# A change to a kernel

A Trainium2 kernel in Tile for eight cores. Each change is traced through the code before it is run; then its result is given, and at the end why.

## The inputs

From the reference program:

~~~python
kernel_name = 'mk_seq_postln_d1_jaxref_r4_d4c86f'
_drawn_inputs = setup_float32
def setup_float32(seed: int=0):
    np.random.seed(seed)
    _w = jnp.asarray
    def _L0_attn_setup():
        import jax, jax.numpy as jnp
        import numpy as np
        B, T, D = (2, 512, 1024)
        H = 32
        HKV = 1
        HD = D // H
        key = jax.random.key(0)
        ks = jax.random.split(key, 9)
        s = lambda fan_in: 1.0 / np.sqrt(fan_in)
        return {'x': jax.random.normal(ks[0], (B, T, D), dtype=jnp.float32), 'wq_w': jax.random.normal(ks[1], (H * HD, D), dtype=jnp.float32) * s(D), 'wq_b': jax.random.normal(ks[2], (H * HD,), dtype=jnp.float32) * 0.02, 'wk_w': jax.random.normal(ks[3], (HKV * HD, D), dtype=jnp.float32) * s(D), 'wk_b': jax.random.normal(ks[4], (HKV * HD,), dtype=jnp.float32) * 0.02, 'wv_w': jax.random.normal(ks[5], (HKV * HD, D), dtype=jnp.float32) * s(D), 'wv_b': jax.random.normal(ks[6], (HKV * HD,), dtype=jnp.float32) * 0.02, 'wo_w': jax.random.normal(ks[7], (D, H * HD), dtype=jnp.float32) * s(H * HD), 'wo_b': jax.random.normal(ks[8], (D,), dtype=jnp.float32) * 0.02}
    _L0_attn_in = _L0_attn_setup()
    def _L0_ffn_setup():
        import jax, jax.numpy as jnp
        import numpy as np
        FP8_MAX = 448.0
        EPS = 1e-12
        key = jax.random.key(0)
        kx, kw = jax.random.split(key)
        x = jax.random.normal(kx, (8, 512, 1024), dtype=jnp.float32)
        weight = jax.random.normal(kw, (1024, 1024), dtype=jnp.float32) * 0.02
        return {'x': x, 'weight': weight}
    _L0_ffn_in = _L0_ffn_setup()
    _d = {'L0_attn_x': _L0_attn_in['x'], 'L0_attn_wq_w': _L0_attn_in['wq_w'], 'L0_attn_wq_b': _L0_attn_in['wq_b'], 'L0_attn_wk_w': _L0_attn_in['wk_w'], 'L0_attn_wk_b': _L0_attn_in['wk_b'], 'L0_attn_wv_w': _L0_attn_in['wv_w'], 'L0_attn_wv_b': _L0_attn_in['wv_b'], 'L0_attn_wo_w': _L0_attn_in['wo_w'], 'L0_attn_wo_b': _L0_attn_in['wo_b'], 'L0_ffn_weight': _L0_ffn_in['weight']}
    _x0 = _d['L0_attn_x']
    _d['L0_attn_x'] = jax.random.normal(jax.random.fold_in(jax.random.key(0), 1), (2, 2048, 1024), dtype=_x0.dtype)
    del _x0
    return _d
def setup_float32(seed=0):
    import zlib
    import numpy as np
    out = dict(_drawn_inputs(seed))
    spreads = {}
    factors = {'L0_attn_wq_b': 31.818, 'L0_attn_wk_b': 64.0, 'L0_attn_wo_b': 3.015}
    for name, (base, spread) in spreads.items():
        noise = np.random.default_rng([zlib.crc32(name.encode()), seed]).standard_normal(out[name].shape)
        drawn = base * np.exp(spread * noise) if base else spread * noise
        out[name] = jnp.asarray(drawn.astype(out[name].dtype))
    for name, factor in factors.items():
        out[name] = (out[name] * factor).astype(out[name].dtype)
    return out
def setup_inputs():
    return {k: jnp.asarray(v).astype(jnp.bfloat16) for k, v in setup_float32(0).items()}
~~~

## The kernel

This version passes the check below.

~~~python
from concourse import bass, mybir
from concourse.libnrt import PhysicalAddress, get_dma_mask_from_physical
from concourse.replica_groups import logical_to_physical_core_id
BF = mybir.dt.bfloat16
F32 = mybir.dt.float32
ACTF = mybir.ActivationFunctionType
ALU = mybir.AluOpType
ENG = mybir.EngineType
AX = mybir.AxisListType
D, H, HD, NT = 1024, 32, 32, 512
EPS = 1e-5
PE_NS = 1 / 1.95
TILES = [3, 1, 0, 2]
ALL8 = [list(range(8))]
def input_shard_spec():
    eight = ("core_a", "core_b", "hbm")
    return {"L0_attn_x": ("core_a", None, None),
            "L0_attn_wo_w": (None, eight)}
def kernel(tc, ins, outs):
    nc = tc.nc
    PSUM = bass.MemoryType.PSUM
    with tc.tile_pool(name="const", bufs=1) as cp, \
         tc.tile_pool(name="pt", bufs=5) as ptp, \
         tc.tile_pool(name="work", bufs=2) as wp, \
         tc.tile_pool(name="ps_s", bufs=2, space=PSUM) as ps_s, \
         tc.tile_pool(name="ps_a", bufs=1, space=PSUM) as ps_a, \
         tc.tile_pool(name="ps_m", bufs=1, space=PSUM) as ps_m, \
         tc.manual_schedule(engines={ENG.PE, ENG.Activation, ENG.DVE, ENG.Pool, ENG.SP}):
        body(tc, nc, ins, outs[0], cp, ptp, wp, ps_s, ps_a, ps_m)
def body(tc, nc, ins, out, cp, ptp, wp, ps_s, ps_a, ps_m):
    startup = tc.tile_pool(name="startup", bufs=1)
    sp = startup.__enter__()
    x = ins["L0_attn_x"]
    wq, bq = ins["L0_attn_wq_w"], ins["L0_attn_wq_b"]
    wk, bk = ins["L0_attn_wk_w"], ins["L0_attn_wk_b"]
    wv, bv = ins["L0_attn_wv_w"], ins["L0_attn_wv_b"]
    wo, bo = ins["L0_attn_wo_w"], ins["L0_attn_wo_b"]
    wf = ins["L0_ffn_weight"]
    def after(dma, dep, why):
        tc.add_manual_dep(dma.ins, dep.ins.name,
                          mybir.DependencyInfo(mybir.DependencyClass.Sync, mybir.DependencyReason.DATA), reason=why)
    pid_s = nc.sync.partition_id()
    c_s = nc.sync.snap(pid_s % 4)
    wkvn = sp.tile([64, D], BF, name="wkvn")
    nc.scalar.dma_start(out=wkvn[0:32, :], in_=wk[:, :])
    nc.scalar.dma_start(out=wkvn[32:64, :], in_=wv[:, :])
    xr = x[0].rearrange("(j c) d -> c j d", c=4)
    xnat = sp.tile([128, 4, D], BF, name="xnat")
    for a in range(4):
        nc.sync.dma_start(out=xnat[:, a, :],
                          in_=xr[bass.ds(c_s, 1), a * 128:(a + 1) * 128, :].rearrange("o j d -> (o j) d"))
    wqn = sp.tile([128, 3, D], BF, name="wqn")
    nc.sync.dma_start(out=wqn[:, 0:2, :], in_=wq[0:256, :].rearrange("(h p) d -> p h d", p=128))
    nc.sync.dma_start(out=wqn[:, 2, :], in_=wq[bass.ds(pid_s * 128, 128), :])
    bnat = sp.tile([32, 128], BF, name="bnat")
    ident = cp.tile([128, 128], BF, name="ident")
    ones = cp.tile([128, 512], BF, name="ones")
    nc.vector.memset(ones[:], 1.0)
    nc.vector.memset(ident[:], 1.0)
    nc.vector.memset(bnat[:], 0.0)
    row = lambda b: b[:].rearrange("(o p) -> o p", o=1)
    nc.scalar.dma_start(out=bnat[16:17, 0:32], in_=row(bk))
    nc.scalar.dma_start(out=bnat[16:17, 32:64], in_=row(bv))
    nc.scalar.dma_start(out=bnat[0:8, :], in_=bq[:].rearrange("(h p) -> h p", p=128))
    nc.scalar.dma_start(out=bnat[8:16, :], in_=bo[:].rearrange("(h p) -> h p", p=128))
    nc.scalar.preload_act_table_set("natural_log_exp_and_others")
    nc.gpsimd.affine_select(out=ident[:], in_=ident[:], pattern=[[-1, 128]], compare_op=ALU.is_equal,
                            fill=0.0, base=0, channel_multiplier=1)
    m4 = sp.tile([32, 4, 128], BF, name="m4")
    nc.vector.memset(m4[:], 1.0)
    nc.gpsimd.affine_select(out=m4[:].rearrange("j c (e i) -> j c e i", e=4),
                            in_=m4[:].rearrange("j c (e i) -> j c e i", e=4),
                            pattern=[[1, 4], [-1, 4], [-4, 32]], compare_op=ALU.is_ge,
                            fill=0.0, base=0, channel_multiplier=4)
    pd = [cp.tile([128, 4, 4, 4, 128], BF, name=f"pd{i}") for i in range(2)]
    def zero_pd(eng, i):
        for e in range(1, 4):
            eng.memset(pd[i][:, e, :, :, 0:32 * e], 0.0)
    zero_pd(nc.gpsimd, 0)
    pid_v = nc.vector.partition_id()
    c_v = nc.vector.snap(pid_v % 4)
    b_v = nc.vector.snap(pid_v // 4)
    msel = sp.tile([32, 128], BF, name="msel")
    nc.vector.tensor_copy(msel[:], m4[:, bass.ds(c_v, 1), :].rearrange("j o p -> j (o p)"))
    warm = ps_s.tile([128, 512], F32, name="warm", tag="s")
    def warmup(n):
        for i in range(n):
            nc.tensor.matmul(warm[:], ones[:, 0:128], ones[:], start=True, stop=True)
    warmup(8)
    wkvT = sp.tile([128, 8, 64], BF, name="wkvT")
    biasT = cp.tile([128, 32], F32, name="biasT")
    mask = cp.tile([128, 32], BF, name="mask")
    pt = ps_a.tile([128, 8, 64], BF, name="tpa", tag="a")
    for d in range(8):
        nc.tensor.transpose(pt[:, d, :], wkvn[:, d * 128:(d + 1) * 128], ident[0:64, 0:64])
    nc.vector.tensor_copy(wkvT[:], pt[:])
    warmup(4)
    xT = sp.tile([128, 8, NT], BF, name="xT")
    kvl = sp.tile([64, NT], BF, name="kvl")
    pkv = ps_m.tile([64, 512], F32, name="pkv", tag="m")
    tps = []
    def kv_mm(a):
        cs = slice(a * 128, (a + 1) * 128)
        for d in range(8):
            nc.tensor.matmul(pkv[:, cs], wkvT[:, d, :], xT[:, d, cs], start=(d == 0), stop=(d == 7))
    tp1 = ps_s.tile([128, 3, 8, 128], BF, name="tp", tag="s")
    tp2 = None
    for a in range(4):
        if a == 3:
            tp2 = ps_s.tile([128, 3, 8, 128], BF, name="tp2", tag="s")
        pt = tp1[:, a, :, :] if a < 3 else tp2[:, 0, :, :]
        for d in range(8):
            nc.tensor.transpose(pt[:, d, :], xnat[:, a, d * 128:(d + 1) * 128], ident[:])
        cs = slice(a * 128, (a + 1) * 128)
        nc.vector.tensor_copy(xT[:, 0:5, cs], pt[:, 0:5, :])
        nc.scalar.copy(xT[:, 5:8, cs], pt[:, 5:8, :])
        if a:
            kv_mm(a - 1)
        else:
            warmup(4)
        if a == 3:
            pt = ps_a.tile([128, 64], BF, name="tpb", tag="a")
            nc.tensor.transpose(pt[:, 0:32], bnat[:], ident[0:32, 0:32])
            nc.tensor.transpose(pt[:, 32:64], msel[:], ident[0:32, 0:32])
            nc.vector.tensor_copy(biasT[:], pt[:, 0:32])
            nc.vector.tensor_copy(mask[:], pt[:, 32:64])
    kv_mm(3)
    kv_evac = nc.vector.tensor_scalar(kvl[:], pkv[:], biasT[0:64, 16:17], None, op0=ALU.add)
    wqTl = sp.tile([128, 3, 8, 128], BF, name="wqTl")
    tq = [ps_a.tile([128, 8, 128], BF, name="tpq", tag="a")[:], tp2[:, 1, :, :], tp2[:, 2, :, :]]
    for k in (0, 2, 1):
        for d in range(8):
            nc.tensor.transpose(tq[k][:, d, :], wqn[:, k, d * 128:(d + 1) * 128], ident[:])
        (nc.scalar.copy if k == 1 else nc.vector.tensor_copy)(wqTl[:, k, :, :], tq[k])
    wqT = sp.tile([128, 8, 8, 128], BF, name="wqT")
    kva = sp.tile([64, 8, NT], BF, name="kva")
    with tc.collective(replica_groups=ALL8, shared_outs=[wqT[:], kva[:]], sems=2) as cc:
        s0, s1 = cc.sems
        i0 = cc.remote_dma_broadcast_einops(kva[:], kvl[:], remote_sem=s0, repeat="R p f -> S p R f")
        i1 = cc.remote_dma_broadcast_einops(wqT[:].rearrange("p r d h -> p r (d h)"),
                                            wqTl[:, 2, :, :].rearrange("p d h -> p (d h)"),
                                            remote_sem=s1, repeat="R p f -> S p R f")
        cc.wait_inc(s0, i0, acquire=[kva[:]])
        cc.wait_inc(s1, i1, acquire=[wqT[:]])
    qT = cp.tile([128, 8, NT], BF, name="qT")
    xbT = cp.tile([128, 8, NT], BF, name="xbT")
    kT = cp.tile([128, 16, 4, 32], BF, name="kT")
    vT = sp.tile([32, 16, 4, 32], BF, name="vT")
    vv = cp.tile([128, 16, 33], BF, name="vv")
    nc.vector.memset(vv[:, :, 32:33], 1.0)
    def pieces(mms, per, hold):
        out_, cur, cols, first = [], [], 0, True
        for i, (c, f) in enumerate(mms):
            cur.append(f)
            cols += c
            if cols >= per or i == len(mms) - 1:
                lastp = i == len(mms) - 1
                out_.append((cols * PE_NS, first, hold if lastp else 0, (lambda fs=cur: [f() for f in fs])))
                cur, cols, first = [], 0, False
        return out_
    def run(items):
        for it in items:
            it[3]()
    tail = [None]
    def mtile(shape, dtype, name):
        if tail[0] is None:
            return ps_m.tile(shape, dtype, name=name, tag="m")
        tail[0] += 1
        return (ps_m, ps_s, ps_s)[tail[0] % 3].tile(shape, dtype, name=name, tag="mss"[tail[0] % 3])
    def wq_l(h, d):
        return wqTl[:, h, d, :] if h < 2 else wqT[:, h, d, :]
    def qa_items(h0, nh, alt=False):
        st = {}
        cs = slice(TILES[0] * 128, TILES[0] * 128 + 128)
        def mm(k, d):
            if k == 0 and d == 0:
                st["pq"] = ps_a.tile([128, nh, 128], F32, name="pq", tag="a") if alt else mtile([128, nh, 128], F32, "pq")
            nc.tensor.matmul(st["pq"][:, k, :], wq_l(h0 + k, d), xT[:, d, cs], start=(d == 0), stop=(d == 7))
            if k == nh - 1 and d == 7:
                nc.vector.tensor_tensor(qT[:, h0:h0 + nh, cs], st["pq"][:],
                                        biasT[:, h0:h0 + nh].unsqueeze(2).to_broadcast([128, nh, 128]), op=ALU.add)
        return pieces([(128, lambda k=k, d=d: mm(k, d)) for k in range(nh) for d in range(8)], 512, 600)
    def qb_items(h):
        st = {}
        lo, hi = (0, 384) if TILES[0] == 3 else (128, 512)
        def mm(d):
            if d == 0:
                st["pq"] = mtile([128, 384], F32, "pq")
            nc.tensor.matmul(st["pq"][:], wq_l(h, d), xT[:, d, lo:hi], start=(d == 0), stop=(d == 7))
            if d == 7:
                nc.vector.tensor_scalar(qT[:, h, lo:hi], st["pq"][:], biasT[:, h:h + 1], None, op0=ALU.add)
        return pieces([(384, lambda d=d: mm(d)) for d in range(8)], 384, 600)
    woT = cp.tile([128, 8, D], BF, name="woT")
    def wo_items():
        st = {}
        def tr(d):
            if d == 0:
                st["p"] = mtile([128, 8, 128], BF, "tpo")
            nc.tensor.transpose(st["p"][:, d, :], won[:, d, :], ident[:])
            if d == 7:
                woS = sp.tile([128, D], BF, name="woS")
                woC = sp.tile([128, D], BF, name="woC")
                sm = sp.tile([128, 2], F32, name="wsum")
                nc.vector.tensor_copy(woS[:], st["p"][:].rearrange("p d h -> p (d h)"))
                nc.vector.reduce_sum(sm[:, 0:1], woS[:], axis=AX.X)
                nc.vector.tensor_scalar(sm[:, 1:2], sm[:, 0:1], 1.0 / D, None, op0=ALU.mult)
                nc.vector.tensor_scalar(woC[:], woS[:], sm[:, 1:2], None, op0=ALU.subtract)
                with tc.collective(replica_groups=ALL8, shared_outs=[woT[:]], sems=1) as cc:
                    (recv,) = cc.sems
                    inc = cc.remote_dma_broadcast_einops(woT[:], woC[:], remote_sem=recv, repeat="R p f -> S p R f")
                    cc.wait_inc(recv, inc, acquire=[woT[:]])
        return pieces([(128, lambda d=d: tr(d)) for d in range(8)], 512, 900)
    def xmean_pre(eng=None):
        for o in range(8):
            nc.gpsimd.tensor_scalar(xbT[:, o, :], xT[:, o, :], biasT[:, 8 + o:9 + o], None, op0=ALU.add)
        xs = sp.tile([128, NT], F32, name="xs")
        nc.gpsimd.tensor_tensor(xs[:], xbT[:, 0, :], xbT[:, 1, :], op=ALU.add)
        for o in range(2, 8):
            nc.gpsimd.tensor_tensor(xs[:], xs[:], xbT[:, o, :], op=ALU.add)
        xs16 = sp.tile([128, 2, NT], BF, name="xs16")
        nc.gpsimd.tensor_copy(xs16[:, 0, :], xs[:])
        nc.gpsimd.tensor_tensor(xs16[:, 1, :], xs[:], xs16[:, 0, :], op=ALU.subtract)
        return xs16
    def xmean_items():
        def f():
            p = mtile([128, 512], F32, "pk")
            for k in range(2):
                nc.tensor.matmul(p[:], ones[:, 0:128], xs16[:, k, :], start=(k == 0), stop=(k == 1))
            xm = sp.tile([128, NT], BF, name="xm")
            nc.vector.tensor_scalar(xm[:], p[:], 1.0 / D, None, op0=ALU.mult)
            for o in range(8):
                nc.gpsimd.tensor_tensor(xbT[:, o, :], xbT[:, o, :], xm[:], op=ALU.subtract)
        return [(525.0, True, 900, f)]
    delayed = []
    now = [0]
    def delay(n, f):
        delayed.append((now[0] + n, f))
    def post_items(t, A):
        last = t == TILES[-1]
        qs = slice(t * 128, (t + 1) * 128)
        st = {}
        hsplit = 6 if last else 8
        def tr(h):
            if h == 0:
                st["AT"] = wp.tile([128, 8, 128], BF, name="AT", tag="AT")
            if h in (0, hsplit):
                st["h0"] = h
                st["p"] = mtile([128, 8, 128], BF, "tpt")
            nc.tensor.transpose(st["p"][:, h - st["h0"], :], A[:, h * 128:(h + 1) * 128], ident[:])
            if h in (hsplit - 1, 7):
                nc.vector.tensor_copy(st["AT"][:, st["h0"]:h + 1, :], st["p"][:, 0:h + 1 - st["h0"], :])
        def wom(ob, k, h, h0, h1):
            o = ob * 4 + k
            if k == 0 and h == h0:
                st["p"] = mtile([128, 4, 128], F32, "pk")
                if ob == 0 and h1 == 8:
                    st["hT"] = wp.tile([128, 8, 128], BF, name="hT", tag="hT")
                    st["hs"] = wp.tile([128, 8, 128], BF, name="hs", tag="hs")
            nc.tensor.matmul(st["p"][:, k, :], woT[:, h, o * 128:(o + 1) * 128], st["AT"][:, h, :],
                             start=(h == h0), stop=(h == h1 - 1))
            if k == 3 and h == h1 - 1:
                os = slice(ob * 4, ob * 4 + 4)
                if h1 < 8:
                    if ob == 0:
                        st["hP"] = cp.tile([128, 8, 128], F32, name="hP")
                    nc.vector.tensor_tensor(st["hP"][:, os, :], st["p"][:], xbT[:, os, qs], op=ALU.add)
                    return
                hT, hs = st["hT"], st["hs"]
                nc.vector.tensor_tensor(hT[:, os, :], st["p"][:], st["hP"][:, os, :] if last else xbT[:, os, qs],
                                        op=ALU.add)
                if last:
                    nc.scalar.activation(hs[:, os, :], hT[:, os, :], ACTF.Square)
                else:
                    nc.gpsimd.tensor_tensor(hs[:, os, :], hT[:, os, :], hT[:, os, :], op=ALU.mult)
        def half(n, i):
            hT = st["hT"]
            if i == 0:
                st["p%d" % n] = mtile([128, 512], F32, "pk")
                if n == 0:
                    if not last:
                        st["u"] = wp.tile([128, D], F32, name="u", tag="u")
                    st["bs"] = wp.tile([128, 2, 6], F32, name="bs", tag="bs")
                    st["s"] = wp.tile([128, 8], F32, name="sm", tag="sm")
            p = st["p%d" % n]
            if i < 8:
                nc.tensor.matmul(p[:], hT[:, i, :], wfn[:, i, n * 512:(n + 1) * 512],
                                 start=(i == 0), stop=False, skip_group_check=True)
            else:
                d = i - 8
                nc.tensor.matmul(p[:, d * 128:(d + 1) * 128], hT[:, 4 * n + d, :], ident[:],
                                 start=False, stop=(d == 3), skip_group_check=True)
            if i == 11:
                if last:
                    nc.vector.bn_stats(st["bs"][:, n, :], p[:])
                else:
                    us = st["u"][:, n * 512:(n + 1) * 512]
                    nc.vector.tensor_copy(us, p[:])
                    nc.vector.bn_stats(st["bs"][:, n, :], us)
        def stats():
            ps = mtile([128, 1], F32, "pst")
            for d in range(8):
                nc.tensor.matmul(ps[:], st["hs"][:, d, :], ones[:, 0:1], start=(d == 0), stop=(d == 7))
            nc.vector.tensor_scalar(st["s"][:, 0:1], ps[:], 1.0 / D, EPS, op0=ALU.mult, op1=ALU.add)
        def fin():
            s = st["s"]
            mv = wp.tile([128, 2], F32, name="mv", tag="mv")
            nc.vector.bn_aggr(mv[:], st["bs"][:])
            nc.vector.scalar_tensor_tensor(s[:, 1:2], s[:, 0:1], EPS, mv[:, 1:2], op0=ALU.mult, op1=ALU.add)
            def act():
                nc.scalar.activation(s[:, 2:3], s[:, 1:2], ACTF.Ln)
                nc.scalar.activation(s[:, 3:4], s[:, 2:3], ACTF.Exp, scale=-0.5)
                y = wp.tile([128, D], BF, name="y", tag="y")
                if last:
                    nc.vector.scalar_tensor_tensor(s[:, 4:5], mv[:, 0:1], -1.0, s[:, 3:4], op0=ALU.mult, op1=ALU.mult)
                    nc.vector.tensor_scalar(y[:, 0:512], st["p0"][:], mv[:, 0:1], s[:, 3:4],
                                            op0=ALU.subtract, op1=ALU.mult)
                    nc.scalar.activation(y[:, 512:1024], st["p1"][:], ACTF.Identity, bias=s[:, 4:5], scale=s[:, 3:4])
                    send(y, t * 128, 2)
                else:
                    nc.vector.tensor_scalar(y[:], st["u"][:], mv[:, 0:1], s[:, 3:4], op0=ALU.subtract, op1=ALU.mult)
                    send(y, t * 128, 1)
            delay(0 if last else 2, act)
        trs = lambda h0, h1: pieces([(128, lambda h=h: tr(h)) for h in range(h0, h1)], 512, 600)
        wos = lambda ob, h0, h1: pieces([(128, lambda k=k, h=h: wom(ob, k, h, h0, h1)) for k in range(4)
                                         for h in range(h0, h1)], 512, 700)
        ffn = lambda n: pieces([(512 if i < 8 else 128, lambda i=i: half(n, i)) for i in range(12)], 512, 1300)
        if last:
            early = trs(0, 6) + wos(0, 0, 6) + wos(1, 0, 6)
            order = [(0, 0, 4), (1, 0, 4), (0, 4, 12), (1, 4, 12)]
            ff = [(0.0, False, 0, lambda n=n, a=a, b=b: [half(n, i) for i in range(a, b)]) for n, a, b in order]
            return early, trs(6, 8) + wos(0, 6, 8) + wos(1, 6, 8) + ff + [(0.0, False, 0, stats), (0.0, False, 0, fin)]
        return [], (trs(0, 8) + wos(0, 0, 8) + wos(1, 0, 8) + ffn(0) + [(8 * 25.0, True, 400, stats)] + ffn(1)
                    + [(0.0, False, 0, fin)])
    sender = {}
    def open_sends():
        late = sender["pool"] = tc.tile_pool(name="late", bufs=1)
        lp = late.__enter__()
        land = []
        for i, t in enumerate(TILES):
            if i < 2:
                land.append(nc.dram_tensor(f"land{i}", [8, 128, D], BF)[:].rearrange("r p d -> p r d"))
            else:
                land.append(lp.tile([128, 8, D], BF, name=f"ya{i}")[:])
        sender["land"] = land
        sender["cm"] = tc.collective(replica_groups=ALL8, shared_outs=land, sems=len(TILES) + 1)
        sender["cc"] = sender["cm"].__enter__()
        sender["n"] = 0
        sender["sem"] = 0
    def close_sends():
        sender["cm"].__exit__(None, None, None)
        sender["pool"].__exit__(None, None, None)
    def send(y, j0, parts):
        if not sender:
            startup.__exit__(None, None, None)
            open_sends()
        cc, i = sender["cc"], sender["n"]
        sender["n"] += 1
        w = D // parts
        land = [(sender["land"][i][:, :, k * w:(k + 1) * w], y[:, k * w:(k + 1) * w]) for k in range(parts)]
        sems = [cc.sems[sender["sem"] + k] for k in range(parts)]
        sender["sem"] += parts
        for arm in tc.SwitchCoreId([ENG.Pool]):
            rank = arm.logical % 8
            phys = [logical_to_physical_core_id(arm.logical - rank + r, arm.node_id_4, trn_type="TRN2")
                    for r in range(8)]
            masks = [get_dma_mask_from_physical(phys[r], phys[0]) for r in range(8)]
            if rank:
                to = PhysicalAddress.from_phys(phys[0], node_id=arm.node_id_4)
                for (ya, yy), recv in zip(land, sems):
                    cc.remote_dma(ya[:, rank, :], yy, remote_sem=recv, pid=to.pnc, routing_id=to.rid,
                                  dma_engine_mask=masks[rank])
            else:
                if i == 0:
                    cc.wait_entry_barrier(synchronizes=[land[0][0]])
                for (ya, _), recv in zip(land, sems):
                    cc.wait_inc(recv, sum(bin(m).count("1") for m in masks[1:]), acquire=[ya])
        with tc.If(pid_s == 0):
            o = [out[b].rearrange("(j c) d -> j c d", c=4)[j0:j0 + 128, :, :] for b in range(2)]
            for k, (ya, yy) in enumerate(land):
                nc.sync.dma_start(out=o[0][:, 0:1, k * w:(k + 1) * w], in_=yy.unsqueeze(1))
            for k, (ya, yy) in enumerate(land):
                nc.sync.dma_start(out=o[0][:, 1:4, k * w:(k + 1) * w], in_=ya[:, 1:4, :])
                nc.sync.dma_start(out=o[1][:, :, k * w:(k + 1) * w], in_=ya[:, 4:8, :])
    def spread(dst, p0, n0, n1):
        src = kva[p0:p0 + 32, bass.ds(b_v * 4, 4), n0 * 32:n1 * 32].rearrange("p e (n i) -> p n e i", i=32)
        return nc.vector.tensor_copy(dst[:, n0:n1, :, :], src)
    spreads = [spread(kT[32 * g:32 * g + 32], 0, 0, 2) for g in range(4)]
    first_spread = spreads[0]
    run(qa_items(0, 2))
    for g in range(4):
        spread(kT[32 * g:32 * g + 32], 0, 2, 16)
    spread(vT[:], 32, 0, 16)
    wfn = cp.tile([128, 8, D], BF, name="wfn")
    won = sp.tile([128, 8, 128], BF, name="won")
    dma = nc.sync.dma_start(out=won[:], in_=wo[:, :].rearrange("(k p) c -> p k c", p=128))
    after(dma, first_spread, "let the exchanges go first")
    for i in range(4):
        nc.sync.dma_start(out=wfn[:, 2 * i:2 * i + 2, :],
                          in_=wf[256 * i:256 * (i + 1), :].rearrange("(k p) n -> p k n", p=128))
    zero_pd(nc.gpsimd, 1)
    xs16 = xmean_pre()
    units = []
    avgroups = []
    def full_units(t, o):
        ids = []
        for m in range(2 * t):
            ids.append([])
            for g in range(4):
                ids[-1].append(len(units))
                units.append(dict(kind=("f",), t=t, g=g, w=512, hg=2 * o + 1,
                                  mm=[(2 * m + k, 2 * o, 2, t * 128, 128, k * 256) for k in range(2)]))
        return ids
    pdn = [0]
    def diag_units(t, pr):
        buf = pdn[0] % 2
        pdn[0] += 1
        ids = {}
        for e, parts in ((0, ((0, 0),)), (1, ((1, 0),)), (2, ((2, 0), (3, 256)))):
            for g in range(4):
                for ee, _ in parts:
                    ids.setdefault(ee, []).append(len(units))
                units.append(dict(kind=("d", e, buf, pr, t), t=t, g=g, w=[512, 384, 384][e], hg=4 * pr + 3,
                                  parts=parts,
                                  mm=[(4 * t + ee, 4 * pr, 4, t * 128 + 32 * ee, 128 - 32 * ee, off)
                                      for ee, off in parts]))
        return buf, ids
    for t in TILES:
        for pr in range(2):
            o = 2 * pr
            f0 = full_units(t, o)
            buf, dg = diag_units(t, pr)
            f1 = full_units(t, o + 1)
            for oo, fu in ((o, f0), (o + 1, f1)):
                seq = []
                df = [("d", e, buf, dg[e]) for e in range(4)]
                ff = [("f", m, fu[m]) for m in range(2 * t)]
                seq = ff + df if oo == o else df + ff
                for i, q in enumerate(seq):
                    avgroups.append(dict(t=t, o=oo, q=q, first=i == 0, last=i == len(seq) - 1,
                                         need=max(q[-1])))
    triples = [list(range(i, min(i + 3, len(units)))) for i in range(0, len(units), 3)]
    def emit_s(tr):
        s = ps_s.tile([128, 3, 512], F32, name="s", tag="s")
        for k in range(2):
            for si, ui in enumerate(tr):
                U = units[ui]
                if k < len(U["mm"]):
                    kb, h0, nh, q0, w, off = U["mm"][k]
                    g = U["g"]
                    nc.tensor.matmul(s[:, si, off:off + nh * w], kT[32 * g:32 * g + 32, kb, :, :].rearrange("p c i -> p (c i)"),
                                     qT[32 * g:32 * g + 32, h0:h0 + nh, q0:q0 + w], start=True, stop=True)
        return s
    SC = float(HD) ** -0.5
    masks = []
    def emit_exp(tr, s):
        p = None
        ns = 0.0
        i = 0
        while i < len(tr):
            U = units[tr[i]]
            j = i
            while j < len(tr) and units[tr[j]]["kind"] == U["kind"]:
                j += 1
            if U["kind"][0] == "f":
                if p is None:
                    p = ptp.tile([128, 3, 512], BF, name="p", tag="p")
                nc.scalar.activation(p[:, i:j, :], s[:, i:j, :], ACTF.Exp, scale=SC)
                for a in range(i, j):
                    units[tr[a]]["loc"] = (p, a)
                ns += (j - i) * 512 / 1.2 + 51
            else:
                buf = U["kind"][2]
                g0 = U["g"]
                for ee, off in U["parts"]:
                    w = 128 - 32 * ee
                    dst = pd[buf][:, ee, g0:g0 + j - i, :, :]
                    nc.scalar.activation(dst[:, :, :, 32 * ee:128],
                                         s[:, i:j, off:off + 4 * w].rearrange("p n (h q) -> p n h q", h=4),
                                         ACTF.Exp, scale=SC)
                    dm = dst[:, :, :, 32 * ee:32 * ee + 32].rearrange("p n h q -> p (n h) q")
                    masks.append((dm, 4 * (j - i)))
                    ns += (j - i) * 4 * w / 1.2 + 51
            i = j
        return ns
    avt = {}
    At = {}
    posts = {}
    def emit_av(G):
        t, o = G["t"], G["o"]
        if G["first"]:
            avt[0] = ps_a.tile([128, 8, 33], F32, name="av", tag="a")
            if o == 0:
                At[t] = wp.tile([128, D], BF, name="A", tag="A")
        a = avt[0]
        q = G["q"]
        lst = []
        if q[0] == "f":
            for k in range(2):
                for g in range(4):
                    p, sl = units[q[2][g]]["loc"]
                    for hl in range(2):
                        lst.append((hl * 4 + g, 2 * q[1] + k, p[:, sl, (k * 2 + hl) * 128:(k * 2 + hl) * 128 + 128]))
        else:
            e, buf = q[1], q[2]
            for g in range(4):
                for hl in range(2):
                    lst.append((hl * 4 + g, 4 * t + e, pd[buf][:, e, g, (o % 2) * 2 + hl, :]))
        for i, (h, kb, lhs) in enumerate(lst):
            nc.tensor.matmul(a[:, h, :], lhs, vv[:, kb, :], start=G["first"] and i == 0, stop=G["last"],
                             skip_group_check=True)
        if G["last"]:
            rc = wp.tile([128, 8], F32, name="rc", tag="rc")
            nc.vector.reciprocal(rc[:], a[:, :, 32])
            nc.vector.tensor_tensor(At[t][:, o * 256:(o + 1) * 256].rearrange("p (h e) -> p h e", e=32), a[:, :, 0:32],
                                    rc[:].unsqueeze(2).to_broadcast([128, 8, 32]), op=ALU.mult)
            if o == 2:
                posts[t] = post_items(t, At[t])
                fill.extend(posts[t][0])
            if o == 3:
                fill.extend(posts[t][1])
        return len(lst) * 25.0
    fill = []
    qdone = {TILES[0]: 1}
    def qmark(t, h):
        def f():
            qdone[t] = h
        return (0.0, False, 0, f)
    fill.extend(qa_items(2, 2) + [qmark(TILES[0], 3)] + qa_items(4, 4) + [qmark(TILES[0], 7)])
    fill.extend(wo_items())
    for h in range(8):
        fill.extend(qb_items(h) + [qmark(-1, h)])
        if h == 2:
            fill.extend(xmean_items())
    clk = dict(pe=0.0, dve=0.0, misc=0.0, av=0.0)
    def on_dve(ready, cost):
        clk["dve"] = max(clk["dve"], ready) + cost
        return clk["dve"]
    def do_fill(it):
        c, need, hold, f = it
        if need:
            clk["pe"] = max(clk["pe"], clk["misc"])
        f()
        clk["pe"] += c
        if hold:
            clk["misc"] = on_dve(clk["pe"] + 250, min(hold, 650)) + 100
            clk["dve"] += max(0, hold - 650)
    def need_q(tr):
        for u in tr:
            t, h = units[u]["t"], units[u]["hg"]
            while qdone.get(t if t == TILES[0] else -1, -1) < h:
                do_fill(fill.pop(0))
    N = len(triples)
    stiles = {0: emit_s(triples[0]), 1: emit_s(triples[1])}
    pv = ps_m.tile([128, 16, 32], BF, name="pv", tag="m")
    for n in range(16):
        nc.tensor.transpose(pv[:, n, :], vT[:, n, :, :].rearrange("p c i -> p (c i)"), ident[0:32, 0:32])
    nc.vector.tensor_copy(vv[:, :, 0:32], pv[:])
    act_end = 500.0
    sready = {0: 0.0, 1: 400.0}
    clk["pe"] = 1800.0
    avq = list(avgroups)
    tof = {}
    pready = {}
    def av_start(G):
        if any(u not in pready for u in G["q"][-1]):
            return None
        r = max(pready[u] for u in G["q"][-1])
        return max(r, clk["av"]) if G["first"] else r
    def do_av():
        G = avq.pop(0)
        clk["pe"] = max(clk["pe"], av_start(G))
        clk["pe"] += emit_av(G)
        if G["last"]:
            clk["av"] = on_dve(clk["pe"] + 250, 500) + 100
    for t in range(N):
        now[0] = t
        tr = triples[t]
        for u in tr:
            tof[u] = t
        if any(units[u]["kind"][0] == "f" for u in tr):
            while len({tof[u] for G in avq if G["q"][0] == "f" for u in G["q"][-1] if u in tof and tof[u] != t}) >= 5:
                do_av()
        act_end = max(act_end, sready[t] + 230) + emit_exp(tr, stiles.pop(t))
        for f in [f for k, f in delayed if k <= t]:
            f()
        delayed[:] = [(k, f) for k, f in delayed if k > t]
        limit = act_end + 750
        while True:
            G = avq[0] if avq else None
            st = av_start(G) if G else None
            late = st is not None and min(G["q"][-1]) <= (triples[t - 2][-1] if t >= 2 else -1)
            can_av = st is not None and st <= clk["pe"] + 60 and clk["pe"] + 400 <= limit
            can_fill = bool(fill) and not (fill[0][1] and clk["misc"] > clk["pe"] + 60) and clk["pe"] + fill[0][0] <= limit
            if can_av and (late or not can_fill):
                do_av()
            elif can_fill:
                do_fill(fill.pop(0))
            else:
                nxt = [v for v in (st, clk["misc"] if fill else None) if v is not None and clk["pe"] < v < act_end - 300]
                if not nxt:
                    break
                clk["pe"] = min(nxt)
        done = act_end + 200
        for dm, n in masks:
            nc.vector.tensor_tensor(dm, dm, mask[:].unsqueeze(1).to_broadcast([128, n, 32]), op=ALU.mult)
            done = on_dve(act_end + 150, 70 + n * 17) + 100
        masks.clear()
        for u in tr:
            pready[u] = done
        if t + 2 < N:
            need_q(triples[t + 2])
            clk["pe"] = max(clk["pe"], act_end + 150) + 108
            stiles[t + 2] = emit_s(triples[t + 2])
            clk["pe"] += 263
            sready[t + 2] = clk["pe"]
            clk["pe"] += 108
    while avq:
        emit_av(avq.pop(0))
    tail[0] = 0
    while fill or delayed:
        if fill:
            fill.pop(0)[3]()
        now[0] += 1
        for f in [f for k, f in delayed if k <= now[0]]:
            f()
        delayed[:] = [(k, f) for k, f in delayed if k > now[0]]
    close_sends()
~~~

## The check

Each version is built for the chip and then run in the instruction-level simulator with its race detector on. The run must end, and the outputs must be finite and agree with the reference within bounds. A version can fail by a data race, a semaphore race, a deadlock, NaN or inf, wrong values, a read of memory that it has not written, or a refusal by the build. The simulator fills memory that was never written with NaN and refuses most reads of bytes that still belong to an earlier tile. Tile gives a tile its slot at its first write; tiles of one tag take their slots in the order in which the code first writes them, while other ready work may be reordered; a deadlock over slots is found when the kernel is built.

## Change 1, to the kernel above

~~~diff
--- before.py
+++ after.py
@@ -12,6 +12,8 @@
 PE_NS = 1 / 1.95
 TILES = [3, 1, 0, 2]
 ALL8 = [list(range(8))]
+NEG = -1e30
+SAFE_SCORE = 60.0
 def input_shard_spec():
     eight = ("core_a", "core_b", "hbm")
     return {"L0_attn_x": ("core_a", None, None),
@@ -54,7 +56,12 @@
     nc.sync.dma_start(out=wqn[:, 2, :], in_=wq[bass.ds(pid_s * 128, 128), :])
     bnat = sp.tile([32, 128], BF, name="bnat")
     ident = cp.tile([128, 128], BF, name="ident")
-    ones = cp.tile([128, 512], BF, name="ones")
+    hsel = cp.tile([128, 4], BF, name="hsel")
+    nrm = cp.tile([128, 16], F32, name="nrm")
+    nc.vector.memset(hsel[:], 0.0)
+    for g in range(4):
+        nc.vector.memset(hsel[32 * g:32 * g + 32, g:g + 1], 1.0)
+    ones = cp.tile([128, 128], BF, name="ones")
     nc.vector.memset(ones[:], 1.0)
     nc.vector.memset(ident[:], 1.0)
     nc.vector.memset(bnat[:], 0.0)
@@ -85,7 +92,8 @@
     warm = ps_s.tile([128, 512], F32, name="warm", tag="s")
     def warmup(n):
         for i in range(n):
-            nc.tensor.matmul(warm[:], ones[:, 0:128], ones[:], start=True, stop=True)
+            for k in range(4):
+                nc.tensor.matmul(warm[:, k * 128:(k + 1) * 128], ones[:], ones[:], start=True, stop=True)
     warmup(8)
     wkvT = sp.tile([128, 8, 64], BF, name="wkvT")
     biasT = cp.tile([128, 32], F32, name="biasT")
@@ -247,6 +255,8 @@
                 st["h0"] = h
                 st["p"] = mtile([128, 8, 128], BF, "tpt")
             nc.tensor.transpose(st["p"][:, h - st["h0"], :], A[:, h * 128:(h + 1) * 128], ident[:])
+            if h == 7:
+                trdone.add(t)
             if h in (hsplit - 1, 7):
                 nc.vector.tensor_copy(st["AT"][:, st["h0"]:h + 1, :], st["p"][:, 0:h + 1 - st["h0"], :])
         def wom(ob, k, h, h0, h1):
@@ -262,7 +272,7 @@
                 os = slice(ob * 4, ob * 4 + 4)
                 if h1 < 8:
                     if ob == 0:
-                        st["hP"] = cp.tile([128, 8, 128], F32, name="hP")
+                        st["hP"] = sender["lp"].tile([128, 8, 128], F32, name="hP")
                     nc.vector.tensor_tensor(st["hP"][:, os, :], st["p"][:], xbT[:, os, qs], op=ALU.add)
                     return
                 hT, hs = st["hT"], st["hs"]
@@ -334,7 +344,7 @@
     sender = {}
     def open_sends():
         late = sender["pool"] = tc.tile_pool(name="late", bufs=1)
-        lp = late.__enter__()
+        lp = sender["lp"] = late.__enter__()
         land = []
         for i, t in enumerate(TILES):
             if i < 2:
@@ -485,11 +495,15 @@
     avt = {}
     At = {}
     posts = {}
+    trdone = set()
     def emit_av(G):
         t, o = G["t"], G["o"]
         if G["first"]:
             avt[0] = ps_a.tile([128, 8, 33], F32, name="av", tag="a")
             if o == 0:
+                k = TILES.index(t)
+                while k >= 2 and TILES[k - 2] not in trdone:
+                    do_fill(fill.pop(0))
                 At[t] = wp.tile([128, D], BF, name="A", tag="A")
         a = avt[0]
         q = G["q"]
@@ -509,29 +523,150 @@
             nc.tensor.matmul(a[:, h, :], lhs, vv[:, kb, :], start=G["first"] and i == 0, stop=G["last"],
                              skip_group_check=True)
         if G["last"]:
-            rc = wp.tile([128, 8], F32, name="rc", tag="rc")
-            nc.vector.reciprocal(rc[:], a[:, :, 32])
-            nc.vector.tensor_tensor(At[t][:, o * 256:(o + 1) * 256].rearrange("p (h e) -> p h e", e=32), a[:, :, 0:32],
-                                    rc[:].unsqueeze(2).to_broadcast([128, 8, 32]), op=ALU.mult)
+            evac_av(t, o, a)
+            last = t == TILES[-1]
             if o == 2:
                 posts[t] = post_items(t, At[t])
-                fill.extend(posts[t][0])
+                if last:
+                    guard(t, (0, 1, 2))
+                    fill.extend(posts[t][0])
             if o == 3:
+                guard(t, (3,) if last else (0, 1, 2, 3))
                 fill.extend(posts[t][1])
         return len(lst) * 25.0
+    def evac_av(t, o, a):
+        rc = wp.tile([128, 8], F32, name="rc", tag="rc")
+        nc.vector.reciprocal(rc[:], a[:, :, 32])
+        nc.vector.tensor_tensor(At[t][:, o * 256:(o + 1) * 256].rearrange("p (h e) -> p h e", e=32), a[:, :, 0:32],
+                                rc[:].unsqueeze(2).to_broadcast([128, 8, 32]), op=ALU.mult)
+    def norm_items(c, src, n):
+        st = {}
+        def sq():
+            st["s"] = wp.tile([128, 512], BF, name="sq", tag="sq")
+            nc.gpsimd.tensor_tensor(st["s"][:, 0:n], src, src, op=ALU.mult)
+        def mm():
+            p = mtile([128, n // 32], F32, "nps")
+            for i in range(n // 128):
+                nc.tensor.matmul(p[:, 4 * i:4 * i + 4], st["s"][:, i * 128:(i + 1) * 128], hsel[:],
+                                 start=True, stop=True)
+            nc.vector.reduce_max(nrm[:, c:c + 1], p[:], axis=AX.X)
+        return (0.0, False, 0, sq), (n // 128 * 25.0, True, 150, mm)
+    flags = {}
+    def flag_items(key, lo, hi):
+        def f():
+            r = wp.tile([128, 2], F32, name="nr", tag="nr")
+            rb = wp.tile([128, 2], BF, name="nrb", tag="nrb")
+            nc.vector.reduce_max(r[:, 0:1], nrm[:, 0:4], axis=AX.X)
+            nc.vector.reduce_max(r[:, 1:2], nrm[:, lo:hi], axis=AX.X)
+            nc.vector.tensor_scalar(rb[:], r[:], 1.03, None, op0=ALU.mult)
+            p = mtile([1, 2, 128], F32, "nps")
+            for i in range(2):
+                nc.tensor.matmul(p[:, i, :], rb[:, i:i + 1], ident[:], start=True, stop=True)
+            m = wp.tile([1, 4], F32, name="nm", tag="nm")
+            fl = cp.tile([1, 1], mybir.dt.int32, name="flag" + key)
+            nc.vector.reduce_max(m[:, 0:2], p[:], axis=AX.X)
+            nc.vector.tensor_tensor(m[:, 2:3], m[:, 0:1], m[:, 1:2], op=ALU.mult)
+            nc.vector.tensor_scalar(m[:, 3:4], m[:, 2:3], SAFE_SCORE * SAFE_SCORE * HD, None, op0=ALU.is_gt)
+            nc.vector.tensor_copy(fl[:], m[:, 3:4])
+            flags[key] = fl
+        return [(300.0, True, 500, f)]
+    regs = {}
+    def guard(t, octets):
+        key = "a" if t == TILES[0] else "b"
+        if key not in regs:
+            while key not in flags:
+                do_fill(fill.pop(0))
+            regs[key] = nc.values_load(flags[key][0:1, 0:1], engines=(ENG.PE, ENG.Activation, ENG.DVE),
+                                       min_val=0, max_val=1)
+        while clk["open"]:
+            do_fill(fill.pop(0))
+        with tc.If(regs[key] == 1):
+            exact(t, octets)
+    def exact(t, octets):
+        qs = slice(t * 128, (t + 1) * 128)
+        mn = wp.tile([128, 4, 128], BF, name="mn", tag="mn", bufs=1)
+        nc.vector.memset(mn[:], 0.0)
+        for e in range(4):
+            if e:
+                nc.vector.memset(mn[:, e, 0:32 * e], NEG)
+            nc.vector.tensor_scalar(mn[:, e, 32 * e:32 * e + 32], mask[:], -1.0, -NEG, op0=ALU.add, op1=ALU.mult)
+        mx = wp.tile([128, 4, 32], F32, name="mx", tag="mx", bufs=1)
+        nc.vector.memset(mx[:], 0.0)
+        for h in range(8 * octets[0], 8 * octets[-1] + 8):
+            g = slice(32 * (h % 4), 32 * (h % 4) + 32)
+            for ch in range(t + 1):
+                p = ps_m.tile([128, 4, 128], F32, name="xs", tag="m")
+                nc.tensor.matmul(p[:], qT[g, h // 4, qs], kT[g, 4 * ch:4 * ch + 4, :, :].rearrange("p n c i -> p n (c i)"),
+                                 start=True, stop=ch < t, skip_group_check=True)
+                if ch == t:
+                    for e in range(4):
+                        nc.tensor.matmul(p[:, e, :], mn[:, e, :], ident[:], start=False, stop=e == 3,
+                                         skip_group_check=True)
+                nc.vector.reduce_max(mx[:, ch, h:h + 1], p[:].rearrange("p e k -> p (e k)"), axis=AX.X)
+        for ch in range(1, t + 1):
+            nc.vector.tensor_tensor(mx[:, 0, :], mx[:, 0, :], mx[:, ch, :], op=ALU.max)
+        negm = wp.tile([128, 32], BF, name="negm", tag="negm", bufs=1)
+        mT = wp.tile([128, 128], BF, name="mT", tag="mT", bufs=1)
+        nc.vector.tensor_scalar(negm[:], mx[:, 0, :], -1.0, None, op0=ALU.mult)
+        nc.vector.memset(mT[:], 0.0)
+        p = ps_m.tile([32, 128], BF, name="xm", tag="m")
+        nc.tensor.transpose(p[:], negm[:], ident[:])
+        nc.vector.tensor_copy(mT[0:32, :], p[:])
+        for o in octets:
+            a = ps_a.tile([128, 8, 33], F32, name="xa", tag="a")
+            for m in range(2 * t + 2):
+                for g in range(4):
+                    p = ps_m.tile([128, 2, 2, 128], F32, name="xp", tag="m")
+                    for k in range(2):
+                        nc.tensor.matmul(p[:, k, :, :], kT[32 * g:32 * g + 32, 2 * m + k, :, :].rearrange("p c i -> p (c i)"),
+                                         qT[32 * g:32 * g + 32, 2 * o:2 * o + 2, qs], start=k == 0, stop=False,
+                                         skip_group_check=True)
+                    for k in range(2):
+                        for hl in range(2):
+                            h = (2 * o + hl) * 4 + g
+                            nc.tensor.matmul(p[:, k, hl, :], ident[:, h:h + 1].to_broadcast([128, 128]), mT[:],
+                                             start=False, stop=False, skip_group_check=True)
+                            e = 2 * m + k - 4 * t
+                            if e >= 0:
+                                nc.tensor.matmul(p[:, k, hl, :], ident[:], mn[:, e, :], start=False, stop=False,
+                                                 skip_group_check=True)
+                    px = wp.tile([128, 4, 128], BF, name="px", tag="px")
+                    nc.scalar.activation(px[:], p[:].rearrange("p k h q -> p (k h) q"), ACTF.Exp, scale=SC)
+                    for k in range(2):
+                        for hl in range(2):
+                            nc.tensor.matmul(a[:, hl * 4 + g, :], px[:, 2 * k + hl, :], vv[:, 2 * m + k, :],
+                                             start=m == 0 and g == 0 and k == 0 and hl == 0, stop=m == 2 * t + 1,
+                                             skip_group_check=True)
+            evac_av(t, o, a)
     fill = []
     qdone = {TILES[0]: 1}
     def qmark(t, h):
         def f():
             qdone[t] = h
         return (0.0, False, 0, f)
+    t0 = slice(TILES[0] * 128, TILES[0] * 128 + 128)
+    kn = [norm_items(c, kT[:, 4 * c:4 * c + 4, :, :].rearrange("p n c i -> p (n c i)"), 512) for c in range(4)]
+    qn = [norm_items(4 + c, qT[:, 4 * c:4 * c + 4, t0], 512) for c in range(2)]
+    lo = 0 if TILES[0] == 3 else 128
+    rn = [norm_items(6 + h, qT[:, h, lo:lo + 384], 384) for h in range(8)]
     fill.extend(qa_items(2, 2) + [qmark(TILES[0], 3)] + qa_items(4, 4) + [qmark(TILES[0], 7)])
+    fill.extend([kn[0][0], kn[1][0]])
     fill.extend(wo_items())
+    fill.extend([kn[0][1], kn[1][1], kn[2][0], kn[3][0]])
     for h in range(8):
         fill.extend(qb_items(h) + [qmark(-1, h)])
+        if h == 0:
+            fill.extend([kn[2][1], kn[3][1], qn[0][0], qn[1][0]])
+        if h == 1:
+            fill.extend([qn[0][1], qn[1][1]] + flag_items("a", 4, 6))
         if h == 2:
             fill.extend(xmean_items())
-    clk = dict(pe=0.0, dve=0.0, misc=0.0, av=0.0)
+        fill.append(rn[h][0])
+        if h:
+            fill.append(rn[h - 1][1])
+    fill.append(rn[7][1])
+    fill.extend(flag_items("b", 6, 14))
+    clk = dict(pe=0.0, dve=0.0, misc=0.0, av=0.0, open=0)
     def on_dve(ready, cost):
         clk["dve"] = max(clk["dve"], ready) + cost
         return clk["dve"]
@@ -539,7 +674,10 @@
         c, need, hold, f = it
         if need:
             clk["pe"] = max(clk["pe"], clk["misc"])
+            clk["open"] = 1
         f()
+        if hold:
+            clk["open"] = 0
         clk["pe"] += c
         if hold:
             clk["misc"] = on_dve(clk["pe"] + 250, min(hold, 650)) + 100
~~~

### Trace

1. The hunks, in diff order.
 - Constants `NEG` and `SAFE_SCORE`.
 - `hsel` [128,4] BF and `nrm` [128,16] F32 join `cp`; `ones` shrinks from 512 to 128 columns.
 - `warmup` issues four 128-column matmuls in place of one of 512.
 - `tr` records `trdone`; `hP` moves from `cp` to the late pool through `sender["lp"]`.
 - `emit_av` drains fill before `A` reuses a slot, calls `evac_av`, and calls `guard`.
 - New: `norm_items` (tags `sq`, `m`), `flag_items` (`nr`, `nrb`, `nm`, `flaga`, `flagb`, `m`), `guard` (register and `tc.If`), `exact` (`mn`, `mx`, `negm`, `mT`, `px`, and PSUM tags `m`, `a`).
 - The fill list gains norm and flag items; `do_fill` tracks `clk["open"]`.

2. `ones`: does any reader pass column 127? The readers are `ones[:, 0:128]` in `xmean_items`, `ones[:, 0:1]` in `stats`, and the warm-up. All fit, and the memset covers the tile. The four warm-up outputs are disjoint 128-column parts of one bank, and nobody reads them. Closed.

3. SBUF bytes per partition, padded to 32.
 - Const: ident 256, hsel 32, nrm 64, ones 256, biasT 128, mask 64, pd 32768, qT 8192, xbT 8192, kT 4096, vv 1056, woT 16384, wfn 16384, flags 64. Sum 87936.
 - `pt`: 5 × 3072 = 15360.
 - Old work tags: AT, hT, hs, y and A at 4096 each, u 8192, and small ones 320. Sum 28992.
 - New work tags: sq 2048, nr 64, nrb 64, nm 64, mn 1024, mx 512, negm 64, mT 256, px 2048. Sum 6144.
 - Startup: wkvn 2048, xnat 8192, wqn 6144, bnat 256, m4 1024, msel 256, wkvT 1024, xT 8192, kvl 1024, wqTl 6144, wqT 16384, kva 8192, vT 4096, won 2048, woS 2048, woC 2048, wsum 32, xs 2048, xs16 2048, xm 1024. Sum 74272.
 - Total 212704. The Trainium skill's SBUF page gives about 208 KiB usable, about 212,800 bytes, so about 100 bytes remain. The late pool with `hP` is 32768 + 4096, less than the startup region it replaces. It fits, narrowly.

4. PSUM: `s` takes 2 × 3 banks, `a` one and `m` one, eight in all. The new tiles `nps` (64 or 48 bytes, and [1,2,128] F32), `xs` (2048), `xp` (2048), `xm` and `xa` all fit one bank. Closed.

5. Can `sender["lp"]` be missing when `hP` is made? It is set at the first `send`, after the first tile's `fin`. Fill is FIFO, and the last tile's early items come behind all of tile 3's post items. The drain at k = 3 waits for `TILES[1]`, whose transposes lie behind tile 3's `fin`. The two-step delay passes well before octet 2 of the last tile reaches its `wom`, and in the tail `now` rises once per item. Closed.

6. The `sq` tag has two slots. The write order is kn0, kn1, kn2, kn3, qn0, qn1, rn0, rn1 and on.
 - kn2 follows the matmuls of kn0 and kn1. qn0 follows kn2's and kn3's.
 - rn0's square is appended at h = 0, while qn0 and qn1 are read only at h = 1. Does Pool then block something PE needs first? Pool stalls at rn0 until `qn[0][1]` runs on PE. Between them PE does `qb_items(1)`, scores and AV. Those need `wqT`, `xT`, `pd` and exps; Pool's part, `zero_pd` and qn0's own square, was issued earlier. No cycle.
 - rn1 needs qn1's matmul, queued before it; rn2 needs rn0's, queued at h = 1. The last, rn7, frees normally. Closed.

7. Norm contents: `hsel` column g is 1 on partitions 32g to 32g+31, so `p[:, 4i+g]` is the squared norm for one row group. For n = 512, i = 0..3 fills 16 columns; for n = 384, 12 of 12. `nrm` columns 0:4 are k, 4:6 the first tile, 6:14 the rest. Flag a reads 0:4 and 4:6 after all six writers; flag b reads 6:14 after `rn[7][1]`. No unwritten column is read. `qT` is read only after `qa` or `qb` of that head wrote it. Closed.

8. Operands of the squares: for qn, `src` is [128,4,128] strided, while `st["s"][:, 0:n]` is [128,512]. Is that refused? Element counts agree at 512. The operands are SBUF only, legal for Pool. Whether the builder demands equal ranks is not shown; the Trainium skill does not say. This stays a risk.

9. Flag value: q has variance near 1 + 0.4 per element, k near 1 + 1.64. Squared norms average about 45 and 84; extremes near 120 and 220 give a product near 26000, about 28000 with 1.03². The threshold is 60·60·32 = 115200. `is_gt` gives 0, the int copy gives 0, and the `If` is skipped. The outputs then rest on the old arithmetic.

10. The guard: `values_load` puts the register on PE, Activation and DVE. Inside `exact`, instructions are only matmul or transpose, `scalar.activation`, and vector ops. No other engine needs the register.

11. Slots at the guard: `exact` first-writes tag `m`. Could an earlier `m` tile still await an accessor emitted later? `while clk["open"]` drains until a holding item. Each `pieces` list opens with need and ends with hold; the norm matmul, flag and xmean items and the other tiles' stats items do both. The last tile's `ff` and `stats` items, which lack both, enter only after the final guard. Tag `a` holds `av`, whose readers are in `evac_av` before the guard. `mn`, `mx`, `negm` and `mT` with one buffer are reused by a later guard only after their readers. Closed.

12. `At[t]` is rewritten by `exact` before its transposes: `posts[t]` enters fill after `guard`. For the last tile, early transposes 0 to 5 read columns 0:768, octets 0 to 2, guarded first; octet 3 later. At k = 2 and 3 the drain emits the old tile's transposes, so `A` gets its slot before any `If` stands between. That closes the possible cycle.

13. Legality inside `exact`: transpose output `xm` BF matches `negm` BF; `ident[:, h:h+1].to_broadcast` is a zero-step stationary operand, within the column-step range the TensorE page gives. K = 32 and K = 128 matmuls go into one bank, and that code is not executed with these inputs.

14. Weighing: no fault is established. The riskiest new access is `exact`'s first write of tag `m` under the `If`, closed by `while clk["open"]`. What remains is the narrow space margin and the rank mismatch in step 8, both build refusals if they bite. A pass is expected.

Verdict before the run: it passes the check (chance of passing: 73 in 100).

### Result

The version passed the check.

## Why change 1 passed

A near version deadlocked:

~~~text
concourse.bass_interp.DeadlockException: Deadlock detected!
Tile xs_1603 (needed by I-1591, BassTileConditionalBlock from kernel.py::575) is waiting for a slot of tag 'm' of pool 'ps_m' (bufs=1); all of that tag's slots are held by pq_1545.
If the tiles on a line above must be live at the same time, raise bufs= for their tag or give some of them another tag.
Core 0, ins I-3933, InstMatmult from kernel.py::197 deadlocked waiting for instruction I-1591, BassTileConditionalBlock from kernel.py::575 to start in instruction I-3933
Core 0, ins I-3934, InstMatmult from kernel.py::197 deadlocked waiting for instruction I-3933, InstMatmult from kernel.py::197 to start in instruction I-3934
[cut]
~~~

From that version to this one:

~~~diff
--- before.py
+++ after.py
@@ -256,4 +256,6 @@
                 st["p"] = mtile([128, 8, 128], BF, "tpt")
             nc.tensor.transpose(st["p"][:, h - st["h0"], :], A[:, h * 128:(h + 1) * 128], ident[:])
+            if h == 7:
+                trdone.add(t)
             if h in (hsplit - 1, 7):
                 nc.vector.tensor_copy(st["AT"][:, st["h0"]:h + 1, :], st["p"][:, 0:h + 1 - st["h0"], :])
@@ -494,4 +496,5 @@
     At = {}
     posts = {}
+    trdone = set()
     def emit_av(G):
         t, o = G["t"], G["o"]
@@ -499,4 +502,7 @@
             avt[0] = ps_a.tile([128, 8, 33], F32, name="av", tag="a")
             if o == 0:
+                k = TILES.index(t)
+                while k >= 2 and TILES[k - 2] not in trdone:
+                    do_fill(fill.pop(0))
                 At[t] = wp.tile([128, D], BF, name="A", tag="A")
         a = avt[0]
@@ -573,4 +579,6 @@
             regs[key] = nc.values_load(flags[key][0:1, 0:1], engines=(ENG.PE, ENG.Activation, ENG.DVE),
                                        min_val=0, max_val=1)
+        while clk["open"]:
+            do_fill(fill.pop(0))
         with tc.If(regs[key] == 1):
             exact(t, octets)
@@ -659,5 +667,5 @@
     fill.append(rn[7][1])
     fill.extend(flag_items("b", 6, 14))
-    clk = dict(pe=0.0, dve=0.0, misc=0.0, av=0.0)
+    clk = dict(pe=0.0, dve=0.0, misc=0.0, av=0.0, open=0)
     def on_dve(ready, cost):
         clk["dve"] = max(clk["dve"], ready) + cost
@@ -667,5 +675,8 @@
         if need:
             clk["pe"] = max(clk["pe"], clk["misc"])
+            clk["open"] = 1
         f()
+        if hold:
+            clk["open"] = 0
         clk["pe"] += c
         if hold:
~~~

The weak place is `guard`, which puts a `tc.If` in the middle of a fill list whose PSUM groups span several items. Tag `m` of `ps_m` has one slot. `qb_items` opens `pq` on its first matmul and frees it only after the eighth, when `tensor_scalar` evacuates it. Each matmul is a separate piece.

In the near version `guard` went straight to `tc.If`. The message shows `xs_1603`, inside the conditional block I-1591, waiting for the slot held by `pq_1545`, while matmul I-3933 waits for I-1591 to start. The block needs `pq` released, but work behind the block must run first. The open group is a `qb` one: line 197, named for I-3933 and I-3934, is the matmul in `qb_items`. The `trdone` lines act only from the third tile on, after every `qb` item, so they do not touch this group.

This version sets `clk["open"]` on an item with `need`, clears it on one with `hold`, and runs `while clk["open"]` before the `If`. So `pq` is complete and evacuated ahead of the block.

The deciding rule combines the one-slot tag in the message with the language's treatment of an `If` as a discrete unit and, in this kernel, `tc.manual_schedule`, which keeps each engine's instructions in the order written. It applies even if the arm is never taken. The fallback's arithmetic on the chip is not run.

The trace in hindsight. The forecast was right. Step 11 decided it: it asked whether an earlier `m` tile had users emitted after the block, and closed that with `while clk["open"]`, the line the near version lacked. No step's conclusion is false here, but step 6 misnames an operand: `qb_items(1)` reads `wqTl`, because `wq_l` uses `wqT` only from `h = 2`. Step 3's 212704 bytes recount correctly. The pass settles step 8's doubt about equal ranks and step 14's about the narrow space margin: the build accepted both. Step 9's extreme norms are an estimate, so its claim that the `If` is skipped, and step 13's reliance on it, are not shown by the result.

To carry over. When a conditional block that writes a one-slot tag is inserted into interleaved work whose engine order is fixed, as by `tc.manual_schedule`, check that every tile of that tag opened earlier has all its writers and readers emitted before the block, even if the arm is not expected to run.
